# A change to a kernel

A Trainium2 kernel in raw Bass. Each change is traced through the code before it is run; then its result is given, and at the end why.

## The inputs

From the reference program:

~~~python
kernel_name = 'mk_adj_resnorm_d2_adj_r2_fd17ea'
_drawn_inputs = setup_inputs
def setup_inputs(seed: int=0):
    np.random.seed(seed)
    _w = jnp.asarray
    def _rec_inputs():
        import jax
        import jax.numpy as jnp
        _gk = jax.random.key(seed)
        x = -0.000125 + 0.9999 * jax.random.normal(jax.random.fold_in(_gk, 1), (8, 1024, 256), jnp.float32)
        _a = jax.random.bernoulli(jax.random.fold_in(_gk, 2), 0.00390625, (1024, 1024))
        _af = _a.astype(jnp.float32)
        adj = _af
        return (x, adj)
    x, adj = _rec_inputs()
    def _L0_gnn_setup():
        import jax, jax.numpy as jnp
        import numpy as np
        ALPHA = 0.2
        key = jax.random.key(seed)
        k0, k1, k2, k3 = jax.random.split(key, 4)
        B, N, C, F = (64, 512, 256, 256)
        x = jax.random.normal(k0, (B, N, C), dtype=jnp.float32)
        W = jax.random.normal(k1, (C, F), dtype=jnp.float32) * (1.414 / np.sqrt(C + F))
        a = jax.random.normal(k2, (2 * F, 1), dtype=jnp.float32) * (1.414 / np.sqrt(2 * F + 1))
        beta = jnp.ones((1,), dtype=jnp.float32)
        mask = (jax.random.uniform(k3, (N, N)) < 0.3).astype(jnp.float32)
        return {'x': x, 'W': W, 'a': a, 'beta': beta, 'mask': mask}
    _L0_gnn_all = _L0_gnn_setup()
    _L0_gnn_in = {k: v for k, v in _L0_gnn_all.items() if k in ('W', 'a', 'beta')}
    del _L0_gnn_all
    def _L1_gnn_setup():
        import jax, jax.numpy as jnp
        import numpy as np
        B, N, F_IN, F_OUT = (16, 1024, 256, 256)
        key = jax.random.key(seed)
        k1, k2, k3 = jax.random.split(key, 3)
        x = jax.random.normal(k1, (B, N, F_IN), dtype=jnp.float32)
        adj = jax.random.uniform(k2, (N, N), dtype=jnp.float32)
        bound = np.sqrt(6.0 / F_OUT)
        weight = jax.random.uniform(k3, (F_IN, F_OUT), dtype=jnp.float32, minval=-bound, maxval=bound)
        bias = jnp.zeros((F_OUT,), dtype=jnp.float32)
        return {'x': x, 'adj': adj, 'weight': weight, 'bias': bias}
    _L1_gnn_all = _L1_gnn_setup()
    _L1_gnn_in = {k: v for k, v in _L1_gnn_all.items() if k in ('weight', 'bias')}
    del _L1_gnn_all
    return {'x': x, 'adj': adj, 'L0_gnn_W': _L0_gnn_in['W'], 'L0_gnn_a': _L0_gnn_in['a'], 'L0_gnn_beta': _L0_gnn_in['beta'], 'L1_gnn_weight': _L1_gnn_in['weight'], 'L1_gnn_bias': _L1_gnn_in['bias']}
def setup_inputs(seed=0):
    import zlib
    import numpy as np
    out = dict(_drawn_inputs(seed))
    spreads = {'L1_gnn_bias': (0.0, 0.1)}
    factors = {'L0_gnn_a': 6.23}
    for name, (base, spread) in spreads.items():
        noise = np.random.default_rng([zlib.crc32(name.encode()), seed]).standard_normal(out[name].shape)
        drawn = base * np.exp(spread * noise) if base else spread * noise
        out[name] = jnp.asarray(drawn.astype(out[name].dtype))
    for name, factor in factors.items():
        out[name] = (out[name] * factor).astype(out[name].dtype)
    return out
~~~

## The kernel

This version passes the check below.

~~~python
from contextlib import ExitStack
import concourse.bass as bass
import concourse.mybir as mybir
F32 = mybir.dt.float32
F32R = mybir.dt.float32r
ALU = mybir.AluOpType
ACT = mybir.ActivationFunctionType
AXX = mybir.AxisListType.X
P = 128
B, N, D = 8, 1024, 256
T = N // P
C = D // P
NT = B * T
PAIRS = T // 2
HALF = T // 2 * P
SLOPE = 0.2
EPS = 1e-5
TINY = 1.2e-38
ZR = 2
SR = 2
XS = 2 * T
def build(nc, x, xT, adj, adjT, W0, a, beta, W1, bias, out):
    with ExitStack() as ctx:
        def sb(name, shape, dt=F32):
            return ctx.enter_context(nc.sbuf_tensor(name, shape, dt))
        def pb(name):
            return ctx.enter_context(nc.psum_tensor(name, [P, 512], F32))
        def sem(name):
            return ctx.enter_context(nc.semaphore(name))
        def rings(columns):
            return [columns[:, i, :] for i in range(columns.shape[1])]
        adj_sb = sb("adj_sb", [P, T, N])
        adjT_hi = sb("adjT_hi", [P, T, N], F32R)
        adjT_lo = sb("adjT_lo", [P, T, N], F32R)
        w0_hi = sb("w0_hi", [P, C, D], F32R)
        w0_lo = sb("w0_lo", [P, C, D], F32R)
        w1_hi = sb("w1_hi", [P, C, D], F32R)
        w1_lo = sb("w1_lo", [P, C, D], F32R)
        ident = sb("ident", [P, P])
        beta_ident = sb("beta_ident", [P, P])
        bias_bc = sb("bias_bc", [P, D])
        beta_bc = sb("beta_bc", [P, 1])
        deg = sb("deg", [P, T])
        deg_pos = sb("deg_pos", [P, T])
        dis = sb("dis", [P, T])
        neg_half = sb("neg_half", [P, T // 2])
        neg_one = sb("neg_one", [P, 2])
        ones = sb("ones", [P, 1])
        rest_sum = sb("rest_sum", [P, T])
        rest_any = sb("rest_any", [P, T])
        rest_max = sb("rest_max", [1, 1])
        need_rest = sb("need_rest", [1, 1], mybir.dt.int32)
        xT_sb = sb("xT_sb", [P, 2, C, 2 * P])
        xs_hi = sb("xs_hi", [P, C, 2 * P], F32R)
        xs_lo = sb("xs_lo", [P, C, 2 * P], F32R)
        h_hi = sb("h_hi", [P, 2, T, D], F32R)
        h_lo = sb("h_lo", [P, 2, T, D], F32R)
        s12 = sb("s12", [P, 2, T, 2])
        s2b = sb("s2b", [P, N])
        score = sb("score", [P, ZR, N])
        prob = sb("prob", [P, N])
        pt_hi = sb("pt_hi", [P, T, P], F32R)
        pt_lo = sb("pt_lo", [P, T, P], F32R)
        elu = sb("elu", [P, D])
        (row_max, neg_max, row_sum, inv_sum, var_eps, rstd, mean_rstd, shift) = rings(
            sb("per_row", [P, 8, SR]))
        o_var_eps, o_rstd, o_mean_rstd, o_shift = rings(sb("o_per_row", [P, 4, 2]))
        stats = sb("stats", [P, SR, 6])
        mv = sb("mv", [P, SR, 2])
        x1 = sb("x1", [P, XS, D])
        x1s_hi = sb("x1s_hi", [P, 2, D], F32R)
        x1s_lo = sb("x1s_lo", [P, 2, D], F32R)
        gt_hi = sb("gt_hi", [P, 2, C, HALF], F32R)
        gt_lo = sb("gt_lo", [P, 2, C, HALF], F32R)
        o_stats = sb("o_stats", [P, 2, 6])
        o_mv = sb("o_mv", [P, 2, 2])
        v12 = sb("v12", [P, C, 2])
        w0_raw = s2b[:, 0:C * D].rearrange("p (c d) -> p c d", c=C)
        a_bc = s2b[:, C * D:C * D + 2 * D]
        w1_raw = score[:, 1, 0:C * D].rearrange("p (c d) -> p c d", c=C)
        products = prob[:, :].rearrange("p (v d) -> p v d", v=2 * C)
        adjT_raw = [x1[:, T + 4 * k:T + 4 * k + 4, :].rearrange("p s d -> p (s d)") for k in range(2)]
        bank_pt = [pb("bank_pt0"), pb("bank_pt1")]
        bank_att = pb("bank_att")
        bank_mix = pb("bank_mix")
        bank_acc = [pb(f"bank_acc{i}") for i in range(4)]
        x_in = [sem(f"x_in{s}") for s in range(XS // 2)]
        out_done = [sem(f"out_done{s}") for s in range(XS // 2)]
        xT_in = [sem(f"xT_in{q}") for q in range(2)]
        adj_in = [sem(f"adj_in{t}") for t in range(T)]
        adjT_in = [sem(f"adjT_in{k}") for k in range(2)]
        w0_in, w1_in, bias_in, beta_in, a_in = (
            sem("w0_in"), sem("w1_in"), sem("bias_in"), sem("beta_in"), sem("a_in"))
        const_done = sem("const_done")
        v_done, w0_rounded, w1_rounded, w_split = sem("v_done"), sem("w0_rounded"), sem("w1_rounded"), sem("w_split")
        beta_done = sem("beta_done")
        adjT_rounded, adjT_split, adjT_checked = sem("adjT_rounded"), sem("adjT_split"), sem("adjT_checked")
        rest_any_done, rest_count_done, rest_max_done, need_rest_ready = (
            sem("rest_any_done"), sem("rest_count_done"), sem("rest_max_done"), sem("need_rest_ready"))
        deg_done, deg_clamped, deg_rooted, dis_ready = (
            sem("deg_done"), sem("deg_clamped"), sem("deg_rooted"), sem("dis_ready"))
        x_rounded, x_split = sem("x_rounded"), sem("x_split")
        h_done, h_rounded, h_split = sem("h_done"), sem("h_rounded"), sem("h_split")
        s_ready, s2row_done, s2b_ready = sem("s_ready"), sem("s2row_done"), sem("s2b_ready")
        z_ready, leaky_done, max_done, negmax_done = (
            sem("z_ready"), sem("leaky_done"), sem("max_done"), sem("negmax_done"))
        exp_done, prob_ready = sem("exp_done"), sem("prob_ready")
        pt_done, pt_rounded, pt_split = sem("pt_done"), sem("pt_rounded"), sem("pt_split")
        att_done, eu_done, em_done, elu_done = sem("att_done"), sem("eu_done"), sem("em_done"), sem("elu_done")
        r_done, stats_done, mv_done, ve_done = sem("r_done"), sem("stats_done"), sem("mv_done"), sem("ve_done")
        rstd_done, x1_ready, x1b_done = sem("rstd_done"), sem("x1_ready"), sem("x1b_done")
        mean_rstd_done, shift_done = sem("mean_rstd_done"), sem("shift_done")
        omean_rstd_done, oshift_done = sem("omean_rstd_done"), sem("oshift_done")
        x1s_done = sem("x1s_done")
        x1s_rounded, x1s_split, x1s_used = sem("x1s_rounded"), sem("x1s_split"), sem("x1s_used")
        gt_rounded, gt_split, product_done = sem("gt_rounded"), sem("gt_split"), sem("product_done")
        acc_done, r2_done, ostats_done, omv_done, ove_done, orstd_done, result_ready = (
            sem("acc_done"), sem("r2_done"), sem("ostats_done"), sem("omv_done"), sem("ove_done"),
            sem("orstd_done"), sem("result_ready"))
        def wait(eng, signal, count):
            if not isinstance(count, int) or count > 0:
                eng.wait_ge(signal, count)
        def live(b, t, shift=0):
            return not isinstance(b, int) or 0 <= T * b + t + shift < NT
        def batch_live(b):
            return not isinstance(b, int) or 0 <= b < B
        def steps(eng, step):
            for g in range(-T // 2, T):
                step(g // T, g // T // 2, g // T % 2, g % T)
            with eng.Fori(0, (B - 2) // 2) as i:
                for b, half, u in ((i * 2 + 1, i, 1), (i * 2 + 2, i + 1, 0)):
                    for t in range(T):
                        step(b, half, u, t)
            for b in (B - 1, B):
                for t in range(T):
                    step(b, b // 2, b % 2, t)
        def x0_part(buffer, q):
            return buffer[:, q // 2, :, q % 2 * 2 * P:(q % 2 + 1) * 2 * P]
        def deg_group(b, t):
            return {-1: 0, 2: 1}.get(T * b + t) if isinstance(b, int) else None
        def slot(u, t, shift=0):
            return (T * u + t + shift) % XS
        def adjT_step(b, t):
            k = T * b + t + 1 if isinstance(b, int) else -1
            return k if 0 <= k < T else None
        def deg_steps(b, t):
            g = T * b + t if isinstance(b, int) else T
            return (0, 1) if g == -T // 2 else (g + T // 2 + 1,) if -T // 2 < g < T // 2 - 1 else ()
        block = ctx.enter_context(nc.Block())
        @block.sync
        def _(sp):
            def load_xT(b, q):
                m = b * PAIRS + q
                wait(sp, h_done, m - 1)
                sp.dma_start(xT_sb[:, q % 2, :, :], xT[m]).then_inc(xT_in[q % 2], 16)
            def load_x(b, u, q):
                s = slot(u, 2 * q)
                sp.dma_start(x1[:, s:s + 2, :], x[b * PAIRS + q]).then_inc(x_in[s // 2], 16)
            def round_(b, half_before, u):
                for c, q in ((b + 1, 2), (b + 1, 3), (b + 2, 0), (b + 2, 1)):
                    if batch_live(c):
                        load_xT(c, q)
                for q in range(PAIRS):
                    s = slot(1 - u, 2 * q)
                    if batch_live(b - 1):
                        sp.wait_ge(result_ready, (b - 1) * PAIRS + q + 2)
                        sp.dma_start(out[(b - 1) * PAIRS + q], x1[:, s:s + 2, :]).then_inc(out_done[s // 2], 16)
                for q in range(PAIRS):
                    s = slot(1 - u, 2 * q)
                    if batch_live(b - 1) and batch_live(b + 1):
                        sp.wait_ge(out_done[s // 2], (half_before + 1) * 16)
                        load_x(b + 1, 1 - u, q)
            load_xT(0, 0)
            sp.dma_start(w0_raw, W0).then_inc(w0_in, 16)
            sp.dma_start(a_bc, a.to_broadcast([P, 2 * D])).then_inc(a_in, 16)
            load_xT(0, 1)
            sp.dma_start(beta_bc[:, :], beta.to_broadcast([P, 1])).then_inc(beta_in, 16)
            sp.dma_start(w1_raw, W1).then_inc(w1_in, 16)
            sp.dma_start(bias_bc[:, :], bias.to_broadcast([P, D])).then_inc(bias_in, 16)
            for t in range(1):
                sp.dma_start(adj_sb[:, t, :], adj[t]).then_inc(adj_in[t], 16)
            load_xT(0, 2)
            load_xT(0, 3)
            for t in range(1, T):
                sp.dma_start(adj_sb[:, t, :], adj[t]).then_inc(adj_in[t], 16)
            for k in range(2):
                sp.dma_start(adjT_raw[k], adjT[k]).then_inc(adjT_in[k], 16)
            load_x(0, 0, 0)
            load_xT(1, 0)
            load_xT(1, 1)
            for q in range(1, PAIRS):
                load_x(0, 0, q)
            for k in range(2, T):
                if k in (3, 4):
                    load_xT(1, k - 1)
                sp.wait_ge(adjT_checked, k - 1)
                sp.dma_start(adjT_raw[k % 2], adjT[k]).then_inc(adjT_in[k % 2], 16)
            sp.wait_ge(adjT_checked, T)
            for q in range(PAIRS):
                load_x(1, 1, q)
            load_xT(2, 0)
            load_xT(2, 1)
            with sp.Fori(0, (B - 4) // 2) as i:
                round_(i * 2 + 1, i, 1)
                round_(i * 2 + 2, i, 0)
            for b in range(B - 3, B + 1):
                round_(b, (b - 1) // 2, b % 2)
            for s in range(XS // 2):
                sp.wait_ge(out_done[s], 16 * (B // 2))
        @block.gpsimd
        def _(pool):
            pool.memset(neg_half[:, :], -0.5).then_inc(omean_rstd_done, 1)
            pool.memset(neg_one[:, :], -1.0).then_inc(result_ready, 1)
            pool.memset(ones[:, :], 1.0)
            pool.memset(ident[:, :], 0.0).then_inc(const_done, 1)
            pool.wait_ge(const_done, 1)
            pool.affine_select(out=ident[:, :], in_=ident[:, :], compare_op=ALU.not_equal, fill=1.0, base=0,
                               pattern=[[-1, P]], channel_multiplier=1).then_inc(const_done, 1)
            pool.wait_ge(const_done, 2)
            def rest_of_x(b, q):
                pool.wait_ge(x_rounded, b * PAIRS + q + 1)
                pool.tensor_tensor(xs_lo[:, :, :], xT_sb[:, q % 2, :, :], xs_hi[:, :, :].bitcast(F32),
                                   ALU.subtract).then_inc(x_split, 1)
            def step(b, half, u, t):
                n = b * T + t
                if batch_live(b + 1) and t < 4:
                    rest_of_x(b + 1, t)
                if live(b, t, -2):
                    k, s = (t - 2) % T, slot(u, t, -2)
                    wait(pool, x1s_used, n - 3)
                    if isinstance(b, int) and n in (2, 6):
                        pool.wait_ge(dis_ready, n // 4 + 1)
                    pool.wait_ge(x1_ready, n - 1)
                    if live(b, t, -1):
                        pool.wait_ge(r_done, n)
                    pool.tensor_tensor(elu[:, :], x1[:, s, :], dis[:, k:k + 1].to_broadcast([P, D]),
                                       ALU.mult).then_inc(x1s_done, 1)
                    pool.wait_ge(x1s_rounded, n - 1)
                    pool.wait_ge(x1s_done, n - 1)
                    pool.tensor_tensor(x1s_lo[:, t % 2, :], elu[:, :], x1s_hi[:, t % 2, :].bitcast(F32),
                                       ALU.subtract).then_inc(x1s_split, 1)
                if live(b, t, -1):
                    k = (t - 1) % SR
                    one = slice(k, k + 1)
                    pool.wait_ge(ve_done, n)
                    pool.tensor_tensor(rstd[:, one], var_eps[:, one], neg_half[:, 0:1], ALU.pow).then_inc(rstd_done, 1)
                    pool.wait_ge(rstd_done, n)
                    pool.tensor_tensor(mean_rstd[:, one], mv[:, k, 0:1], rstd[:, one],
                                       ALU.mult).then_inc(mean_rstd_done, 1)
                    pool.wait_ge(mean_rstd_done, n)
                    pool.tensor_tensor(shift[:, one], mean_rstd[:, one], neg_one[:, 0:1],
                                       ALU.mult).then_inc(shift_done, 1)
                if batch_live(b - 1) and t >= 4:
                    m = (b - 1) * PAIRS + t - 3
                    pool.wait_ge(result_ready, m)
                    pool.wait_ge(ove_done, m)
                    pool.tensor_tensor(o_rstd[:, :], o_var_eps[:, :], neg_half[:, 0:2], ALU.pow).then_inc(orstd_done, 1)
                    pool.wait_ge(orstd_done, m)
                    pool.tensor_tensor(o_mean_rstd[:, :], o_mv[:, :, 0], o_rstd[:, :],
                                       ALU.mult).then_inc(omean_rstd_done, 1)
                    pool.wait_ge(omean_rstd_done, m + 1)
                    pool.tensor_tensor(o_shift[:, :], o_mean_rstd[:, :], neg_one[:, :], ALU.mult).then_inc(oshift_done, 1)
                if live(b, t, -2):
                    s = slot(u, t, -2)
                    if isinstance(b, int) and n == 2:
                        pool.wait_ge(bias_in, 16)
                    pool.wait_ge(x1s_split, n - 1)
                    pool.tensor_tensor(x1[:, s, :], x1[:, s, :], bias_bc[:, :], ALU.add).then_inc(x1b_done, 1)
                if live(b, t, 2):
                    k = (t + 2) % SR
                    pool.wait_ge(max_done, n + 3)
                    pool.tensor_tensor(neg_max[:, k:k + 1], row_max[:, k:k + 1], neg_one[:, 0:1],
                                       ALU.mult).then_inc(negmax_done, 1)
                if live(b, t):
                    s = slot(u, t)
                    pool.wait_ge(x_in[s // 2], (half + 1) * 16)
                    pool.wait_ge(elu_done, n + 1)
                    pool.tensor_tensor(x1[:, s, :], x1[:, s, :], elu[:, :], ALU.add).then_inc(r_done, 1)
                i = deg_group(b, t)
                if i is not None:
                    cols = slice(4 * i, 4 * i + 4)
                    pool.wait_ge(deg_clamped, i + 1)
                    pool.tensor_tensor(dis[:, cols], deg[:, cols], neg_half[:, :], ALU.pow).then_inc(deg_rooted, 1)
            steps(pool, step)
        @block.scalar
        def _(act):
            act.wait_ge(w0_in, 16)
            nc.scalar.activation(w0_hi[:, :, :], w0_raw, ACT.Copy).then_inc(w0_rounded, 1)
            def round_h(b, par, q):
                act.wait_ge(h_done, b * PAIRS + q + 1)
                nc.scalar.activation(h_hi[:, par, 2 * q:2 * q + 2, :], bank_mix[:, :].rearrange(
                    "p (j d) -> p j d", j=2), ACT.Copy).then_inc(h_rounded, 1)
            def normalize_out(b, u, q):
                act.wait_ge(oshift_done, b * PAIRS + q + 1)
                for i in range(2):
                    s = slot(u, 2 * q + i)
                    last = nc.scalar.activation(x1[:, s, :], x1[:, s, :], ACT.Identity,
                                                scale=o_rstd[:, i:i + 1], bias=o_shift[:, i:i + 1])
                last.then_inc(result_ready, 1)
            def round_gt(b, i):
                if i == 0:
                    act.wait_ge(acc_done, b + 1)
                else:
                    act.wait_ge(x1s_used, b * T + T)
                for c in range(C):
                    nc.scalar.activation(gt_hi[:, i, c, :], bank_acc[2 * i + c][:, :], ACT.Copy).then_inc(gt_rounded, 1)
            def copy_s2(b, i):
                if i == 0:
                    wait(act, z_ready, b * T)
                act.wait_ge(s2row_done, b * 2 + i + 1)
                nc.scalar.activation(s2b[:, i * HALF:(i + 1) * HALF], bank_mix[:, :], ACT.Copy).then_inc(s2b_ready, 1)
            for q in range(PAIRS):
                act.wait_ge(h_done, q + 1)
                nc.scalar.activation(h_hi[:, 0, 2 * q:2 * q + 2, :], bank_acc[q][:, :].rearrange(
                    "p (j d) -> p j d", j=2), ACT.Copy).then_inc(h_rounded, 1)
            act.wait_ge(w1_in, 16)
            nc.scalar.activation(w1_hi[:, :, :], w1_raw, ACT.Copy).then_inc(w1_rounded, 1)
            def step(b, half, u, t):
                n = b * T + t
                if live(b, t, -2):
                    k, s = (t - 2) % T, slot(u, t, -2)
                    if isinstance(b, int) and n in (2, 6):
                        act.wait_ge(dis_ready, n // 4 + 1)
                    wait(act, x1s_used, n - 3)
                    act.wait_ge(x1_ready, n - 1)
                    nc.scalar.activation(x1s_hi[:, t % 2, :], x1[:, s, :], ACT.Copy,
                                         scale=dis[:, k:k + 1]).then_inc(x1s_rounded, 1)
                if batch_live(b - 1) and t == 2:
                    round_gt(b - 1, 0)
                if live(b, t, 1):
                    k = (t + 1) % SR
                    wait(act, pt_done, n * 2 + 2)
                    act.wait_ge(negmax_done, n + 2)
                    nc.scalar.activation(prob[:, :], score[:, k % ZR, :], ACT.Exp,
                                         bias=neg_max[:, k:k + 1],
                                         accum_out=row_sum[:, k:k + 1]).then_inc(exp_done, 1)
                if batch_live(b + 1) and t == 5:
                    copy_s2(b + 1, 0)
                if live(b, t):
                    act.wait_ge(att_done, n + 1)
                    wait(act, r_done, n)
                    if live(b, t, -2):
                        act.wait_ge(x1s_split, n - 1)
                    nc.scalar.activation(elu[:, :], bank_att[:, 0:D], ACT.Exp,
                                         scale=inv_sum[:, t % SR:t % SR + 1]).then_inc(eu_done, 1)
                if batch_live(b + 1) and t < 4:
                    round_h(b + 1, 1 - u, t)
                if batch_live(b + 1) and t == 5:
                    copy_s2(b + 1, 1)
                if live(b, t, 1):
                    for i in range(2):
                        act.wait_ge(pt_done, n * 2 + 3 + i)
                        nc.scalar.activation(pt_hi[:, 4 * i:4 * i + 4, :], bank_pt[i][:, :].rearrange(
                            "p (k q) -> p k q", k=4), ACT.Copy).then_inc(pt_rounded, 1)
                if live(b, t, -1):
                    k, s = (t - 1) % SR, slot(u, t, -1)
                    act.wait_ge(shift_done, n)
                    nc.scalar.activation(x1[:, s, :], x1[:, s, :], ACT.Identity, scale=rstd[:, k:k + 1],
                                         bias=shift[:, k:k + 1]).then_inc(x1_ready, 1)
                if batch_live(b - 1) and t >= 4:
                    normalize_out(b - 1, 1 - u, t - 4)
                if live(b, t, 3):
                    tz = (t + 3) % T
                    par = u if t + 3 < T else 1 - u
                    if tz == 0:
                        act.wait_ge(s2b_ready, b * 2 + 4)
                    if isinstance(b, int) and n == -2:
                        act.wait_ge(w_split, 2)
                    wait(act, exp_done, n + 2)
                    nc.scalar.activation(score[:, (t + 3) % ZR, :], s2b[:, :], ACT.Identity,
                                         bias=s12[:, par, tz, 0:1]).then_inc(z_ready, 1)
                if batch_live(b - 1) and t == 2:
                    round_gt(b - 1, 1)
                k = adjT_step(b, t)
                if k is not None:
                    act.wait_ge(adjT_split, k + 1)
                    nc.scalar.activation(adjT_raw[k % 2], adjT_lo[:, k, :].bitcast(F32), ACT.Abs,
                                         accum_out=rest_sum[:, k:k + 1]).then_inc(adjT_checked, 1)
            steps(act, step)
        @block.vector
        def _(dve):
            dve.memset(row_max[:, :], 0.0)
            dve.wait_ge(w0_in, 16)
            dve.wait_ge(a_in, 16)
            for c in range(C):
                for j in range(2):
                    last = dve.tensor_tensor_reduce(out=products[:, 2 * c + j, :], in0=w0_raw[:, c, :], in1=a_bc[:, j * D:(j + 1) * D],
                                                    scale=1.0, scalar=0.0, op0=ALU.mult, op1=ALU.add,
                                                    accum_out=v12[:, c, j:j + 1])
            last.then_inc(v_done, 1)
            dve.wait_ge(w0_rounded, 1)
            dve.tensor_tensor(w0_lo[:, :, :], w0_raw, w0_hi[:, :, :].bitcast(F32), ALU.subtract).then_inc(w_split, 1)
            def split_x(b, q):
                m = b * PAIRS + q
                dve.wait_ge(xT_in[q % 2], (b * 2 + q // 2 + 1) * 16)
                if isinstance(b, int) and b == 0:
                    dve.tensor_copy(x0_part(gt_hi, q), xT_sb[:, q % 2, :, :]).then_inc(x_rounded, 1)
                    dve.wait_ge(x_rounded, m + 1)
                    dve.tensor_tensor(x0_part(gt_lo, q), xT_sb[:, q % 2, :, :],
                                      x0_part(gt_hi, q).bitcast(F32), ALU.subtract).then_inc(x_split, 1)
                else:
                    dve.wait_ge(h_done, m)
                    dve.tensor_copy(xs_hi[:, :, :], xT_sb[:, q % 2, :, :]).then_inc(x_rounded, 1)
            def rest_of_h(b, par, q, bank):
                dve.wait_ge(h_rounded, b * PAIRS + q + 1)
                dve.tensor_tensor(h_lo[:, par, 2 * q:2 * q + 2, :], bank[:, :].rearrange("p (j d) -> p j d", j=2),
                                  h_hi[:, par, 2 * q:2 * q + 2, :].bitcast(F32), ALU.subtract).then_inc(h_split, 1)
            def rest_of_gt(b, i):
                for c in range(C):
                    dve.wait_ge(gt_rounded, b * 4 + 2 * i + c + 1)
                    dve.tensor_tensor(gt_lo[:, i, c, :], bank_acc[2 * i + c][:, :], gt_hi[:, i, c, :].bitcast(F32),
                                      ALU.subtract).then_inc(gt_split, 1)
            def residual(b, u, q):
                if q == 0:
                    dve.wait_ge(x1b_done, b * T + T)
                dve.wait_ge(product_done, b * PAIRS + q + 1)
                for j in range(2):
                    m = 2 * q + j
                    s = slot(u, m)
                    dve.scalar_tensor_tensor(out=x1[:, s, :], in0=bank_mix[:, j * D:(j + 1) * D],
                                             scalar=dis[:, m:m + 1], in1=x1[:, s, :], op0=ALU.mult,
                                             op1=ALU.add).then_inc(r2_done, 1)
            def step(b, half, u, t):
                n = b * T + t
                out_pair = batch_live(b - 1) and t >= 4
                if batch_live(b + 1) and t == 0:
                    split_x(b + 1, 0)
                if batch_live(b - 1) and t == 2:
                    rest_of_gt(b - 1, 0)
                if batch_live(b - 1) and t == 3:
                    rest_of_gt(b - 1, 1)
                if out_pair:
                    q = t - 4
                    residual(b - 1, 1 - u, q)
                    for i in range(2):
                        s = slot(1 - u, 2 * q + i)
                        dve.wait_ge(r2_done, b * T - T + 2 * q + i + 1)
                        dve.bn_stats(o_stats[:, i, :], x1[:, s, :]).then_inc(ostats_done, 1)
                    dve.wait_ge(omean_rstd_done, b * PAIRS - PAIRS + q + 1)
                    dve.wait_ge(ostats_done, b * T - T + 2 * q + 2)
                if live(b, t, -1):
                    dve.wait_ge(stats_done, n)
                if live(b, t, 2):
                    k = (t + 2) % ZR
                    dve.wait_ge(z_ready, n + 3)
                    dve.scalar_tensor_tensor(out=score[:, k, :], in0=score[:, k, :], scalar=SLOPE,
                                             in1=score[:, k, :], op0=ALU.mult, op1=ALU.max).then_inc(leaky_done, 1)
                if out_pair:
                    for i in range(2):
                        dve.bn_aggr(o_mv[:, i, :], o_stats[:, i, :]).then_inc(omv_done, 1)
                    dve.wait_ge(omv_done, b * T - T + 2 * q + 2)
                    dve.tensor_scalar(o_var_eps[:, :], o_mv[:, :, 1], EPS, None, ALU.add).then_inc(ove_done, 1)
                if live(b, t, -1):
                    k = (t - 1) % SR
                    dve.bn_aggr(mv[:, k, :], stats[:, k, :]).then_inc(mv_done, 1)
                    if live(b, t, 2):
                        dve.wait_ge(leaky_done, n + 3)
                    dve.wait_ge(mv_done, n)
                    dve.tensor_scalar(var_eps[:, k:k + 1], mv[:, k, 1:2], EPS, None, ALU.add).then_inc(ve_done, 1)
                if live(b, t, 1):
                    k, m = (t + 1) % SR, (t + 1) % T
                    dve.wait_ge(exp_done, n + 2)
                    dve.reciprocal(inv_sum[:, k:k + 1], row_sum[:, k:k + 1])
                    if isinstance(b, int) and n == -1:
                        dve.wait_ge(beta_done, 1)
                    dve.scalar_tensor_tensor(out=prob[:, m * P:(m + 1) * P], in0=beta_ident[:, :],
                                             scalar=row_sum[:, k:k + 1], in1=prob[:, m * P:(m + 1) * P],
                                             op0=ALU.mult, op1=ALU.add).then_inc(prob_ready, 1)
                if live(b, t, 2):
                    k = (t + 2) % SR
                    m = (t + 2) % T
                    if isinstance(b, int) and n + 2 < T:
                        dve.wait_ge(adj_in[m], 16)
                    if not live(b, t, -1):
                        dve.wait_ge(leaky_done, n + 3)
                    dve.tensor_tensor_reduce(out=score[:, k % ZR, :], in0=score[:, k % ZR, :], in1=adj_sb[:, m, :],
                                             scale=1.0, scalar=-3.4e38, op0=ALU.mult, op1=ALU.max,
                                             accum_out=row_max[:, k:k + 1]).then_inc(max_done, 1)
                if live(b, t):
                    dve.wait_ge(eu_done, n + 1)
                    dve.tensor_scalar(elu[:, :], elu[:, :], 1.0, -1.0,
                                      ALU.min, ALU.add).then_inc(em_done, 1)
                if batch_live(b + 1) and live(b, t) and t < 4:
                    dve.tensor_copy(s12[:, 1 - u, 2 * t:2 * t + 2, :],
                                    bank_att[:, D:D + 4].rearrange("p (j v) -> p j v", v=2)).then_inc(s_ready, 1)
                if live(b, t):
                    e = elu[:, :]
                    dve.wait_ge(em_done, n + 1)
                    dve.scalar_tensor_tensor(out=e, in0=bank_att[:, 0:D], scalar=inv_sum[:, t % SR:t % SR + 1],
                                             in1=e, op0=ALU.mult, op1=ALU.max).then_inc(elu_done, 1)
                if live(b, t, 1):
                    for i in range(2):
                        dve.wait_ge(pt_rounded, n * 2 + 3 + i)
                        dve.tensor_tensor(pt_lo[:, 4 * i:4 * i + 4, :], bank_pt[i][:, :].rearrange(
                            "p (k q) -> p k q", k=4), pt_hi[:, 4 * i:4 * i + 4, :].bitcast(F32),
                            ALU.subtract).then_inc(pt_split, 1)
                if batch_live(b + 1) and t < 4:
                    rest_of_h(b + 1, 1 - u, t, bank_mix)
                if batch_live(b + 1) and t < 3:
                    split_x(b + 1, t + 1)
                if live(b, t):
                    k = t % SR
                    dve.wait_ge(r_done, n + 1)
                    dve.bn_stats(stats[:, k, :], x1[:, slot(u, t), :]).then_inc(stats_done, 1)
                k = adjT_step(b, t)
                if k is not None:
                    dve.wait_ge(adjT_in[k % 2], 16 * (k // 2 + 1))
                    dve.tensor_copy(adjT_hi[:, k, :], adjT_raw[k % 2]).then_inc(adjT_rounded, 1)
                    dve.wait_ge(adjT_rounded, k + 1)
                    dve.tensor_tensor(adjT_lo[:, k, :], adjT_raw[k % 2], adjT_hi[:, k, :].bitcast(F32),
                                      ALU.subtract).then_inc(adjT_split, 1)
                for m in deg_steps(b, t):
                    dve.wait_ge(adj_in[m], 16)
                    dve.reduce_sum(deg[:, m:m + 1], adj_sb[:, m, :], AXX).then_inc(deg_done, 1)
                i = deg_group(b, t)
                if i is not None:
                    cols = slice(4 * i, 4 * i + 4)
                    dve.wait_ge(deg_done, 4 * i + 4)
                    dve.tensor_scalar(deg_pos[:, cols], deg[:, cols], 0.0, None, ALU.is_gt)
                    dve.tensor_scalar(deg[:, cols], deg[:, cols], TINY, None, ALU.max).then_inc(deg_clamped, 1)
                i = deg_group(b, t - 1)
                if i is not None:
                    cols = slice(4 * i, 4 * i + 4)
                    dve.wait_ge(deg_rooted, i + 1)
                    dve.tensor_tensor(dis[:, cols], dis[:, cols], deg_pos[:, cols], ALU.mult).then_inc(dis_ready, 1)
                if isinstance(b, int) and T * b + t == T - 1:
                    dve.wait_ge(adjT_checked, T)
                    dve.tensor_scalar(rest_any[:, :], rest_sum[:, :], 0.0, None, ALU.not_equal).then_inc(rest_any_done, 1)
                    dve.wait_ge(rest_count_done, 1)
                    dve.reduce_max(rest_max[:, :], bank_mix[0:1, 0:T], AXX).then_inc(rest_max_done, 1)
                    dve.wait_ge(rest_max_done, 1)
                    dve.tensor_scalar(need_rest[:, :], rest_max[:, :], 0.0, None, ALU.is_gt).then_inc(need_rest_ready, 1)
            for q in range(PAIRS):
                split_x(0, q)
                if q:
                    rest_of_h(0, 0, q - 1, bank_acc[q - 1])
            dve.wait_ge(h_done, PAIRS)
            dve.tensor_copy(s12[:, 0, :, :], bank_mix[:, 0:2 * T].rearrange("p (j v) -> p j v", v=2)).then_inc(s_ready, PAIRS)
            rest_of_h(0, 0, PAIRS - 1, bank_acc[PAIRS - 1])
            dve.wait_ge(w1_rounded, 1)
            dve.tensor_tensor(w1_lo[:, :, :], w1_raw, w1_hi[:, :, :].bitcast(F32), ALU.subtract).then_inc(w_split, 1)
            dve.wait_ge(const_done, 2)
            dve.wait_ge(beta_in, 16)
            dve.tensor_scalar(beta_ident[:, :], ident[:, :], beta_bc[:, :], None, ALU.mult).then_inc(beta_done, 1)
            steps(dve, step)
        @block.tensor
        def _(pe):
            def product(bank, lhs, rhs, pieces, first=True, last=True, skip=False):
                passes = [(l, r, p) for p in pieces for l, r in ((0, 0), (0, 1), (1, 0))]
                for j, (l, r, p) in enumerate(passes):
                    mm = pe.matmul(bank, lhs[l](p), rhs[r](p), start=first and j == 0,
                                   stop=last and j == len(passes) - 1, skip_group_check=skip)
                return mm
            def make_s(b, q, bank, at, first):
                pe.wait_ge(xT_in[q % 2], (b * 2 + q // 2 + 1) * 16)
                for j in range(2):
                    for c in range(C):
                        pe.matmul(bank[:, at + 2 * j:at + 2 * j + 2], xT_sb[:, q % 2, c, j * P:(j + 1) * P],
                                  v12[:, c, :], start=first and c == 0, stop=c == C - 1,
                                  skip_group_check=not first)
            def make_h(b, q, parts, bank):
                pe.wait_ge(x_split, b * PAIRS + q + 1)
                for j in range(2):
                    cols = slice(j * P, (j + 1) * P)
                    x_parts = [lambda c, s=s: s[:, c, cols] for s in parts]
                    mm = product(bank[:, j * D:(j + 1) * D], x_parts,
                                 [lambda c, w=w: w[:, c, :] for w in (w0_hi, w0_lo)], range(C))
                mm.then_inc(h_done, 1)
            def s2_rows(b, par, i):
                if i == 0:
                    pe.wait_ge(s_ready, b * PAIRS + PAIRS)
                for j in range(4):
                    mm = pe.transpose(bank_mix[:, j * P:(j + 1) * P],
                                      s12[:, par, 4 * i + j, 1:2].to_broadcast([P, P]), ident[:, :])
                mm.then_inc(s2row_done, 1)
            def attend(u, i):
                return product(bank_att[:, 0:D], [lambda k, p=p: p[:, k, :] for p in (pt_hi, pt_lo)],
                               [lambda k, h=h: h[:, u, k, 0:D] for h in (h_hi, h_lo)],
                               range(4 * i, 4 * i + 4), first=i == 0, last=i == 1)
            def accumulate(par, k, i, need_rest_value):
                def one_pass(l, r, first=False, last=False):
                    for c in range(C):
                        mm = pe.matmul(bank_acc[2 * i + c][:, :], l[:, par, c * P:(c + 1) * P],
                                       r[:, k, i * HALF:(i + 1) * HALF], start=first and k == 0,
                                       stop=last and k == T - 1)
                    return mm
                one_pass(x1s_hi, adjT_hi, first=True)
                if need_rest_value is None:
                    one_pass(x1s_hi, adjT_lo)
                else:
                    with pe.If(need_rest_value != 0):
                        one_pass(x1s_hi, adjT_lo)
                mm = one_pass(x1s_lo, adjT_hi, last=True)
                return mm
            def times_w1(q):
                for j in range(2):
                    cols = slice((q % 2 * 2 + j) * P, (q % 2 * 2 + j + 1) * P)
                    mm = product(bank_mix[:, j * D:(j + 1) * D],
                                 [lambda c, g=g: g[:, q // 2, c, cols] for g in (gt_hi, gt_lo)],
                                 [lambda c, w=w: w[:, c, :] for w in (w1_hi, w1_lo)], range(C))
                mm.then_inc(product_done, 1)
            pe.wait_ge(v_done, 1)
            for q in range(PAIRS):
                make_s(0, q, bank_mix, 4 * q, True)
                if q == 0:
                    pe.wait_ge(w_split, 1)
                make_h(0, q, [x0_part(g, q) for g in (gt_hi, gt_lo)], bank_acc[q])
            pe.wait_ge(const_done, 2)
            loaded = []
            def rest_flag(b):
                return None if isinstance(b, int) and b < 1 else loaded[0]
            def step(b, half, u, t):
                n = b * T + t
                if live(b, t):
                    if t == 0:
                        pe.wait_ge(h_split, b * PAIRS + PAIRS)
                    wait(pe, elu_done, n)
                    pe.wait_ge(pt_split, n * 2 + 1)
                    attend(u, 0)
                    if batch_live(b + 1) and t < 4:
                        make_s(b + 1, t, bank_att, D, False)
                if batch_live(b + 1) and t == 5:
                    if isinstance(b, int) and b == 0:
                        pe.wait_ge(h_split, 2 * PAIRS)
                    wait(pe, r2_done, b * T - T + 4)
                    s2_rows(b + 1, 1 - u, 0)
                if live(b, t):
                    pe.wait_ge(pt_split, n * 2 + 2)
                    attend(u, 1).then_inc(att_done, 1)
                if batch_live(b + 1) and t < 4:
                    if t > 0:
                        pe.wait_ge(h_split, b * PAIRS + PAIRS + t)
                    make_h(b + 1, t, [xs_hi, xs_lo], bank_mix)
                if batch_live(b + 1) and t == 5:
                    pe.wait_ge(s2b_ready, b * 2 + 3)
                    s2_rows(b + 1, 1 - u, 1)
                if live(b, t, 1):
                    pe.wait_ge(prob_ready, n + 2)
                    for i in range(2):
                        for j in range(4):
                            k = 4 * i + j
                            mm = pe.transpose(bank_pt[i][:, j * P:(j + 1) * P], prob[:, k * P:(k + 1) * P],
                                              ident[:, :])
                        mm.then_inc(pt_done, 1)
                if live(b, t, -3):
                    k = (t - 3) % T
                    if k == 0:
                        wait(pe, gt_split, b * 4)
                    accumulate((t - 1) % 2, k, 1, rest_flag(b)).then_inc(x1s_used, 1)
                if live(b, t, -2):
                    k = (t - 2) % T
                    if isinstance(b, int) and n - 2 < T:
                        pe.wait_ge(adjT_split, k + 1)
                    if k == 0:
                        wait(pe, gt_split, b * 4 - 2)
                    pe.wait_ge(x1s_split, n - 1)
                    mm = accumulate(t % 2, k, 0, rest_flag(b))
                    if k == T - 1:
                        mm.then_inc(acc_done, 1)
                if batch_live(b - 1) and 3 <= t < 7:
                    q = t - 3
                    if batch_live(b + 1) and t == 3:
                        pe.wait_ge(h_split, b * PAIRS + 2 * PAIRS)
                    elif batch_live(b + 1) and t == 5:
                        pe.wait_ge(s2b_ready, b * 2 + 4)
                    elif t > 3:
                        pe.wait_ge(r2_done, b * T - T + 2 * q)
                    if q % 2 == 0:
                        pe.wait_ge(gt_split, b * 4 - 2 + q)
                    times_w1(q)
                if isinstance(b, int) and n == T - 1:
                    pe.wait_ge(rest_any_done, 1)
                    pe.wait_ge(s2b_ready, 4)
                    pe.matmul(bank_mix[0:1, 0:T], ones[:, :], rest_any[:, :], start=True,
                              stop=True).then_inc(rest_count_done, 1)
                    pe.wait_ge(need_rest_ready, 1)
                    loaded.append(pe.value_load(need_rest[0:1, 0:1], min_val=0, max_val=1))
            steps(pe, step)
def kernel(x, adj, L0_gnn_W, L0_gnn_a, L0_gnn_beta, L1_gnn_weight, L1_gnn_bias):
    import numpy as np
    import concourse.bacc as bacc
    from concourse.bass_utils import run_bass_kernel_spmd
    x = np.asarray(x)
    adj = np.asarray(adj)
    pairs = B * PAIRS
    arrays = {
        "x_d": x.reshape(pairs, 2, P, D).transpose(0, 2, 1, 3),
        "xT_d": x.reshape(pairs, 2 * P, C, P).transpose(0, 3, 2, 1),
        "adj_d": adj.reshape(T, P, N),
        "adjT_d": adj.T.reshape(T, P, N),
        "W0_d": np.asarray(L0_gnn_W).reshape(C, P, D).transpose(1, 0, 2),
        "a_d": np.asarray(L0_gnn_a).reshape(1, 2 * D),
        "beta_d": np.asarray(L0_gnn_beta).reshape(1, 1),
        "W1_d": np.asarray(L1_gnn_weight).reshape(C, P, D).transpose(1, 0, 2),
        "bias_d": np.asarray(L1_gnn_bias).reshape(1, D),
    }
    arrays = {name: np.ascontiguousarray(v) for name, v in arrays.items()}
    nc = bacc.Bacc("TRN2", target_bir_lowering=False, num_devices=1)
    args = [nc.dram_tensor(name, v.shape, mybir.dt.from_np(v.dtype), kind="ExternalInput").ap()
            for name, v in arrays.items()]
    out = nc.dram_tensor("out_d", (pairs, P, 2, D), F32, kind="ExternalOutput").ap()
    build(nc, *args, out)
    result = run_bass_kernel_spmd(nc, [arrays], core_ids=[0]).results[0]["out_d"]
    return np.ascontiguousarray(result.transpose(0, 2, 1, 3)).reshape(B, N, D)
~~~

## The check

Each version is built for the chip and then run in the instruction-level simulator with its race detector on. The run must end, and the outputs must be finite and agree with the reference within bounds. A version can fail by a data race, a semaphore race, a deadlock, NaN or inf, wrong values, a read of memory that it has not written, or a refusal by the build. The simulator fills memory that was never written with NaN and refuses most reads of bytes that still belong to an earlier tile.

## Change 1, to the kernel above

~~~diff
--- before.py
+++ after.py
@@ -62,8 +62,8 @@
         pt_hi = sb("pt_hi", [P, T, P], F32R)
         pt_lo = sb("pt_lo", [P, T, P], F32R)
         elu = sb("elu", [P, D])
-        (row_max, neg_max, row_sum, inv_sum, var_eps, rstd, mean_rstd, shift) = rings(
-            sb("per_row", [P, 8, SR]))
+        (neg_inv, row_max, neg_max, row_sum, inv_sum, var_eps, rstd, mean_rstd, shift) = rings(
+            sb("per_row", [P, 9, SR]))
         o_var_eps, o_rstd, o_mean_rstd, o_shift = rings(sb("o_per_row", [P, 4, 2]))
         stats = sb("stats", [P, SR, 6])
         mv = sb("mv", [P, SR, 2])
@@ -104,7 +104,7 @@
         s_ready, s2row_done, s2b_ready = sem("s_ready"), sem("s2row_done"), sem("s2b_ready")
         z_ready, leaky_done, max_done, negmax_done = (
             sem("z_ready"), sem("leaky_done"), sem("max_done"), sem("negmax_done"))
-        exp_done, prob_ready = sem("exp_done"), sem("prob_ready")
+        exp_done, inv_done, prob_ready = sem("exp_done"), sem("inv_done"), sem("prob_ready")
         pt_done, pt_rounded, pt_split = sem("pt_done"), sem("pt_rounded"), sem("pt_split")
         att_done, eu_done, em_done, elu_done = sem("att_done"), sem("eu_done"), sem("em_done"), sem("elu_done")
         r_done, stats_done, mv_done, ve_done = sem("r_done"), sem("stats_done"), sem("mv_done"), sem("ve_done")
@@ -275,7 +275,7 @@
                     s = slot(u, t)
                     pool.wait_ge(x_in[s // 2], (half + 1) * 16)
                     pool.wait_ge(elu_done, n + 1)
-                    pool.tensor_tensor(x1[:, s, :], x1[:, s, :], elu[:, :], ALU.add).then_inc(r_done, 1)
+                    pool.tensor_tensor(x1[:, s, :], x1[:, s, :], elu[:, :], ALU.subtract).then_inc(r_done, 1)
                 i = deg_group(b, t)
                 if i is not None:
                     cols = slice(4 * i, 4 * i + 4)
@@ -343,6 +343,9 @@
                         act.wait_ge(x1s_split, n - 1)
                     nc.scalar.activation(elu[:, :], bank_att[:, 0:D], ACT.Exp,
                                          scale=inv_sum[:, t % SR:t % SR + 1]).then_inc(eu_done, 1)
+                    act.wait_ge(eu_done, n + 1)
+                    nc.scalar.activation(elu[:, :], elu[:, :], ACT.Relu, scale=-1.0,
+                                         bias=ones[:, :]).then_inc(em_done, 1)
                 if batch_live(b + 1) and t < 4:
                     round_h(b + 1, 1 - u, t)
                 if batch_live(b + 1) and t == 5:
@@ -460,12 +463,14 @@
                 if live(b, t, 1):
                     k, m = (t + 1) % SR, (t + 1) % T
                     dve.wait_ge(exp_done, n + 2)
-                    dve.reciprocal(inv_sum[:, k:k + 1], row_sum[:, k:k + 1])
+                    dve.reciprocal(inv_sum[:, k:k + 1], row_sum[:, k:k + 1]).then_inc(inv_done, 1)
                     if isinstance(b, int) and n == -1:
                         dve.wait_ge(beta_done, 1)
                     dve.scalar_tensor_tensor(out=prob[:, m * P:(m + 1) * P], in0=beta_ident[:, :],
                                              scalar=row_sum[:, k:k + 1], in1=prob[:, m * P:(m + 1) * P],
                                              op0=ALU.mult, op1=ALU.add).then_inc(prob_ready, 1)
+                    dve.wait_ge(inv_done, n + 2)
+                    dve.tensor_scalar(neg_inv[:, k:k + 1], inv_sum[:, k:k + 1], -1.0, None, ALU.mult)
                 if live(b, t, 2):
                     k = (t + 2) % SR
                     m = (t + 2) % T
@@ -476,18 +481,15 @@
                     dve.tensor_tensor_reduce(out=score[:, k % ZR, :], in0=score[:, k % ZR, :], in1=adj_sb[:, m, :],
                                              scale=1.0, scalar=-3.4e38, op0=ALU.mult, op1=ALU.max,
                                              accum_out=row_max[:, k:k + 1]).then_inc(max_done, 1)
-                if live(b, t):
+                if batch_live(b + 1) and live(b, t) and t < 4:
                     dve.wait_ge(eu_done, n + 1)
-                    dve.tensor_scalar(elu[:, :], elu[:, :], 1.0, -1.0,
-                                      ALU.min, ALU.add).then_inc(em_done, 1)
-                if batch_live(b + 1) and live(b, t) and t < 4:
                     dve.tensor_copy(s12[:, 1 - u, 2 * t:2 * t + 2, :],
                                     bank_att[:, D:D + 4].rearrange("p (j v) -> p j v", v=2)).then_inc(s_ready, 1)
                 if live(b, t):
                     e = elu[:, :]
                     dve.wait_ge(em_done, n + 1)
-                    dve.scalar_tensor_tensor(out=e, in0=bank_att[:, 0:D], scalar=inv_sum[:, t % SR:t % SR + 1],
-                                             in1=e, op0=ALU.mult, op1=ALU.max).then_inc(elu_done, 1)
+                    dve.scalar_tensor_tensor(out=e, in0=bank_att[:, 0:D], scalar=neg_inv[:, t % SR:t % SR + 1],
+                                             in1=e, op0=ALU.mult, op1=ALU.min).then_inc(elu_done, 1)
                 if live(b, t, 1):
                     for i in range(2):
                         dve.wait_ge(pt_rounded, n * 2 + 3 + i)
~~~

### Trace

1. Hunks in order.
 - `per_row` grows from `[P, 8, SR]` to `[P, 9, SR]`, with `neg_inv` as ring 0.
 - A semaphore `inv_done` is added.
 - The Pool residual add becomes `ALU.subtract`.
 - ACT gains `wait_ge(eu_done, n + 1)` and an in-place Relu on `elu` that increments `em_done`.
 - On DVE, `reciprocal` now increments `inv_done`. After `prob_ready` comes a wait on it and a write of `neg_inv[k]`.
 - The DVE min/add on `elu` is gone. Its `eu_done` wait stays only for the `s12` copy at `t < 4`.
 - The final DVE instruction takes `neg_inv` and `ALU.min`.

2. Do the shapes and the space hold? `rings` yields `columns.shape[1]` = 9 views, and nine names unpack them. The large buffers per partition, in bytes:
 - adj_sb and adjT 98304, weights 8192, the two identities and bias_bc 2048;
 - xT_sb 4096, xs 4096, h 32768, s2b 4096, score 8192, prob 4096, pt 8192, elu 1024;
 - x1 16384, x1s 4096, gt 16384.

 These come to 211968. The small ones are 200 (beta_bc through need_rest), s12 128, per_row 72, o_per_row/stats/mv 96, and o_stats/o_mv/v12 80, which is 576. The total is 212544. The Trainium skill's SBUF page gives about 208 KiB usable, so a few hundred bytes remain. If every tensor were rounded to 32 bytes, about 256 would be added, giving 212800, which still fits. Rounding to 64 would already have overflowed the passing version, so it is excluded. One more semaphore on top of well under a hundred stays below the 256 on the core, of which some are reserved.

3. Is the algebra right? Let z = bank_att * inv_sum and e = exp(z). The old buffer was max(z, min(e, 1) - 1). Relu with `scale=-1.0` and bias 1 gives max(1 - e, 0). The last DVE instruction gives min(-z, max(1 - e, 0)). For z = 2 that is min(-2, 0) = -2, and `x1 - elu` adds 2. For z = -1 it is min(1, 0.632) = 0.632, and the subtraction adds -0.632. Both match ELU. In the algebra, a large e that overflowed would give Relu of minus infinity, which is 0, just as min(e, 1) - 1 did. Multiplying the reciprocal by -1 is exact, so no precision is lost.

4. Who writes `ones` before ACT reads it? Pool issues `pool.memset(ones[:, :], 1.0)` and then `pool.memset(ident[:, :], 0.0).then_inc(const_done, 1)`. Each Q7 core works in order, and completion of the ident memset requires all eight cores, so count 1 covers `ones`. ACT never waits on `const_done` itself. PE, however, runs `pe.wait_ge(const_done, 2)` before its steps, and the first Relu at n = 0 follows `act.wait_ge(att_done, 1)`, a PE increment issued after that wait. The bytes are therefore written and ordered. The operand is `[P, 1]` fp32, a legal per-partition bias, and Relu belongs to the set that holds exp.

5. Does the `inv_done` count match? First trip n = -1: the reciprocal raises it to 1, and the wait is n + 2 = 1. In the middle, n = 20: 22 increments, wait 22. Last live trip n = 62: 64 against 64. Only DVE increments it, one per trip, and the wait sits between the reciprocal and the reader of `inv_sum`. That meets the Vector page's warning that a same-engine scalar or tail read can be stale without a semaphore.

6. `neg_inv` has no increment of its own. Could the final instruction read it stale as a scalar? Take row n = 5. It is written in step 4, after `prob_ready` for row 5. Later in step 4 DVE performs the two `pt_lo` subtractions, raising `pt_split` to 4*2+4 = 12. In step 5 PE waits `pt_split >= 5*2 + 2 = 12` before `attend(u, 1)` raises `att_done` to 6. ACT waits on that, then raises `eu_done` to 6 and `em_done` to 6, and DVE waits `em_done >= 6`. The in-order DVE queue puts the `neg_inv` write before the completed `pt_lo`, and the chain returns to the reader. Row 0 works alike: the write is in step -1, `pt_split` reaches 2, and PE waits for 2. Row 63 is written in step 62 and has the same chain.

7. Is a slot overwritten too soon? In step n, `neg_inv[(n+1)%2]` replaces row n-1's value. Its reader ended with `elu_done` = n, Pool waited for that before `r_done` = n, and DVE waited on `r_done` >= n before `bn_stats` in step n-1. That closes it. For `inv_sum`, the ACT Exp of row n-1 comes before its Relu, and DVE waited on `em_done` >= n in step n-1. So the `eu_done` wait dropped at t >= 4 is subsumed by `em_done`.

8. `elu` between engines. ACT's Exp still waits `r_done >= n` and, when row n-2 is live, `x1s_split >= n - 1`, so Pool's scratch use of `elu` is over. Exp then Relu in place on the same engine is separated by `act.wait_ge(eu_done, n + 1)`. DVE reads after `em_done >= n + 1`. Pool reads after `elu_done >= n + 1`, and its next scratch write comes under `pool.wait_ge(r_done, n)` in the following step. Step n+1's scratch write needs `r_done` = n+1, hence row n's subtraction is done.

9. Is bank_att touched by two engines at once? At t < 4 with a following batch, the `s12` copy still has `dve.wait_ge(eu_done, n + 1)`, so Exp's PSUM read has ended. Relu touches only SBUF and may run beside the copy. The final DVE read comes after `em_done`. PE's next `attend` waits `elu_done`, and that increment follows the copy on DVE's own queue. In batch 7 there is no copy, and at t = 4 to 7 none either, so every bank_att read by DVE has a wait after Exp.

10. Semaphore and cycle questions. `em_done` had DVE as its sole incrementer and now has ACT alone, one per live row: row 0 gives 1, row 63 gives 64. Its only waiter is DVE. ACT's new wait names its own preceding increment, and the new DVE wait names its own earlier reciprocal. Neither needs a later instruction of another engine, so no cycle arises. The former `em_done` producer is removed from DVE.

11. Operand rules. The final DVE instruction still has one PSUM tensor input and one SBUF input, with an SBUF `[P, 1]` scalar. The `neg_inv` instruction is SBUF to SBUF. Pool subtracts SBUF fp32 tensors only, as it does for `xs_lo`.

12. Weighing: no step left a fault open. The riskiest new access is the DVE read of `neg_inv` without its own signal, closed by `pe.wait_ge(pt_split, n * 2 + 2)` leading through `att_done` and `em_done`. Next comes ACT's read of `ones`, closed by `pe.wait_ge(const_done, 2)`. The forecast is a pass, with the remaining doubt on the thin SBUF margin and on how strictly ordering through a queue is judged.

Verdict before the run: it passes the check (chance of passing: 93 in 100).

### Result

The version passed the check.

## Why change 1 passed

A near version failed with a data race:

~~~text
PsumBankConflict: PSUM bank conflict (core 0): DVE READ(bank_att) and the earlier PE WRITE(bank_att) both use PSUM bank 2, partitions 0-31, and nothing orders them: the earlier instruction is PE instruction #108 and engine DVE is only synchronized with PE instructions through #80.
Prior Instruction I-3809 :  PE Matmult out=[dt.float32@bank_att_set:[[512, 128], [1, 256]]] in=[dt.float32r@h_hi_set+1792:[[4096, 128], [1, 256]], dt.float32r@pt_lo_set+896:[[1024, 128], [1, 128]]] start_tensor_calc=False stop_tensor_calc=True tile_size=(128, 128) tile_position=(0, 0)  update:S[att_done]++1
[cut]
~~~

From that version to this one:

~~~diff
--- before.py
+++ after.py
@@ -483,4 +483,5 @@
                                              accum_out=row_max[:, k:k + 1]).then_inc(max_done, 1)
                 if batch_live(b + 1) and live(b, t) and t < 4:
+                    dve.wait_ge(eu_done, n + 1)
                     dve.tensor_copy(s12[:, 1 - u, 2 * t:2 * t + 2, :],
                                     bank_att[:, D:D + 4].rearrange("p (j v) -> p j v", v=2)).then_inc(s_ready, 1)
~~~

The easiest place to break was the DVE `s12` copy out of `bank_att[:, D:D + 4]`. Before the change it stood behind `dve.wait_ge(eu_done, n + 1)`, which belonged to the min/add on `elu`. That instruction moved to ACT as the Relu, and the next DVE wait, `dve.wait_ge(em_done, n + 1)`, comes only after the copy. The version holds because the `eu_done` wait was kept inside the `t < 4` branch. ACT raises `eu_done` from the Exp that reads `bank_att`, and that Exp follows `act.wait_ge(att_done, n + 1)`, so one wait orders the copy after PE's writes and after ACT's read.

The near version lacks exactly this line. Its message names a DVE READ of `bank_att` against the PE Matmult with `update:S[att_done]++1`. The operands `pt_lo_set+896` and `h_hi_set+1792` are k = 7 (7 * 128 and 7 * 256), the last pass of `attend(u, 1)`. DVE was synchronized with PE only through #80, while the write is #108. The Matmult writes columns 0 to 255 and the copy reads 256 to 259. The message still reports a conflict, as the PSUM page's rule goes by bank and 32-partition quadrant, not by address. The DVE reader is likely the copy, since only its wait differs.

`neg_inv` holds through `pt_split`, `att_done` and `em_done`.

On a chip. No chip run of this version is shown, and a pass in the simulator leaves that open.

The trace in hindsight. The forecast was right, and its reasons hold. Step 9 decided it: it quoted `dve.wait_ge(eu_done, n + 1)` before the copy and named the batches and steps without a copy. Steps 6 and 7 rightly closed the unsignalled `neg_inv` write and its reuse; 12 against `pt_split` >= 12 recounts. Step 2's byte sum recounts to 212544, with a few hundred bytes left of about 208 KiB. One phrase there is false: "well under a hundred" semaphores. The printed code declares 96 before the change and 97 with `inv_done`, still below the 256 on the core, of which some are reserved. The result settles the doubt over the thin SBUF margin and the checker's acceptance of ordering through a queue. Step 12 ranked `neg_inv` and `ones` as riskiest, yet the near run shows that the copy's wait was the exposed place.

To carry over. When an instruction moves to another engine and its wait goes with it, list the later instructions on the old engine that relied on that wait, above all PSUM reads, and check them by bank and quadrant rather than by columns.
